# Pass 0 sends every fourth group through the high/low fp32r split, with a reserved low-part slot and renumbered split counters

A Trainium2 kernel in raw Bass, reviewed for correctness before it was run.

## The reference

~~~python
import numpy as np
import jax
import jax.numpy as jnp
def _softmax(x, axis=-1):
    return jax.nn.softmax(x, axis=axis)
def _gelu(x):
    return jax.nn.gelu(x, approximate=True)
def _silu(x):
    return jax.nn.silu(x)
def _sigmoid(x):
    return jax.nn.sigmoid(x)
def _layernorm(x, axis=-1, eps=1e-5):
    m = jnp.mean(x, axis=axis, keepdims=True)
    v = jnp.var(x, axis=axis, keepdims=True)
    return (x - m) / jnp.sqrt(v + eps)
def _scatter_add(tgt, idx, src, axis=0):
    return tgt.at[idx].add(src)
def _segment_sum(src, seg, n):
    return jax.ops.segment_sum(src, seg, n)
kernel_name = 'mk_adj_resnorm_d4_adj_128_875174'
def setup_inputs(seed: int = 0):
    np.random.seed(seed)
    _w = jnp.asarray
    def _rec_inputs():
        import jax
        import jax.numpy as jnp
        _gk = jax.random.key(seed)
        x = -0.000929 + 1 * jax.random.normal(jax.random.fold_in(_gk, 1), (8192, 128), jnp.float32)
        _a = jax.random.bernoulli(jax.random.fold_in(_gk, 2), 0.000976562, (8192, 8192))
        _a = jnp.logical_or(_a, jnp.eye(8192, dtype=bool))
        _af = _a.astype(jnp.float32)
        _af = _af * jax.random.uniform(jax.random.fold_in(_gk, 3), (8192, 8192), jnp.float32, 0.05, 1)
        adj = _af
        return x, adj
    x, adj = _rec_inputs()
    def _L0_gnn_setup():
        import jax, jax.numpy as jnp
        import numpy as np
        N = 8192
        H = 128
        key = jax.random.key(seed)
        k_x, k_A, k_W = jax.random.split(key, 3)
        x = jax.random.normal(k_x, (N, H), dtype=jnp.float32)
        A = jax.random.uniform(k_A, (N, N), dtype=jnp.float32)
        alpha = jnp.array([0.5], dtype=jnp.float32)
        bound = 1.0 / np.sqrt(H)
        W = jax.random.uniform(k_W, (H, H), dtype=jnp.float32, minval=-bound, maxval=bound)
        b = jnp.zeros((H,), dtype=jnp.float32)
        t = jnp.zeros((1,), dtype=jnp.float32)
        return {'t': t, 'x': x, 'A': A, 'alpha': alpha, 'W': W, 'b': b}
    _L0_gnn_all = _L0_gnn_setup()
    _L0_gnn_in = {k: v for k, v in _L0_gnn_all.items() if k in ('t', 'alpha', 'W', 'b', )}
    del _L0_gnn_all
    def _L1_gnn_setup():
        import jax, jax.numpy as jnp
        import numpy as np
        N, E, D = (8192, 8192, 128)
        key = jax.random.key(seed)
        k1, k2 = jax.random.split(key)
        X = jax.random.normal(k1, (N, D), dtype=jnp.float32)
        H = jax.random.uniform(k2, (N, E), dtype=jnp.float32)
        return {'X': X, 'H': H}
    _L1_gnn_all = _L1_gnn_setup()
    _L1_gnn_in = {k: v for k, v in _L1_gnn_all.items() if k in ()}
    del _L1_gnn_all
    def _L2_gnn_setup():
        import jax, jax.numpy as jnp
        import numpy as np
        N_NODES = 8192
        IN_FEATURES = 128
        OUT_FEATURES = 128
        key = jax.random.key(seed)
        k_x, k_adj, k_w, k_b = jax.random.split(key, 4)
        x = jax.random.normal(k_x, (N_NODES, IN_FEATURES), dtype=jnp.float32)
        adj = jax.random.uniform(k_adj, (N_NODES, N_NODES), dtype=jnp.float32)
        bound = 1.0 / np.sqrt(IN_FEATURES)
        W = jax.random.uniform(k_w, (OUT_FEATURES, IN_FEATURES), dtype=jnp.float32, minval=-bound, maxval=bound)
        b = jax.random.uniform(k_b, (OUT_FEATURES,), dtype=jnp.float32, minval=-bound, maxval=bound)
        return {'x': x, 'adj': adj, 'W': W, 'b': b}
    _L2_gnn_all = _L2_gnn_setup()
    _L2_gnn_in = {k: v for k, v in _L2_gnn_all.items() if k in ('W', 'b', )}
    del _L2_gnn_all
    def _L3_gnn_setup():
        import jax, jax.numpy as jnp
        import numpy as np
        N = 8192
        F_IN = 128
        F_OUT = 128
        key = jax.random.key(seed)
        k1, k2, k3, k4, k5 = jax.random.split(key, 5)
        x = jax.random.normal(k1, (N, F_IN), dtype=jnp.float32)
        adj = jax.random.uniform(k2, (N, N), dtype=jnp.float32)
        kernel = jax.random.normal(k3, (F_IN, F_OUT), dtype=jnp.float32) * 0.05
        bias = jax.random.normal(k4, (F_OUT,), dtype=jnp.float32) * 0.05
        beta = jax.random.uniform(k5, (N,), dtype=jnp.float32)
        return {'x': x, 'adj': adj, 'kernel': kernel, 'bias': bias, 'beta': beta}
    _L3_gnn_all = _L3_gnn_setup()
    _L3_gnn_in = {k: v for k, v in _L3_gnn_all.items() if k in ('kernel', 'bias', 'beta', )}
    del _L3_gnn_all
    return {
        "x": x,
        "adj": adj,
        "L0_gnn_t": _L0_gnn_in["t"],
        "L0_gnn_alpha": _L0_gnn_in["alpha"],
        "L0_gnn_W": _L0_gnn_in["W"],
        "L0_gnn_b": _L0_gnn_in["b"],
        "L2_gnn_W": _L2_gnn_in["W"],
        "L2_gnn_b": _L2_gnn_in["b"],
        "L3_gnn_kernel": _L3_gnn_in["kernel"],
        "L3_gnn_bias": _L3_gnn_in["bias"],
        "L3_gnn_beta": _L3_gnn_in["beta"],
    }
def reference(x, adj, L0_gnn_t, L0_gnn_alpha, L0_gnn_W, L0_gnn_b, L2_gnn_W, L2_gnn_b, L3_gnn_kernel, L3_gnn_bias, L3_gnn_beta):
    import jax
    import jax.numpy as jnp
    def _L0_gnn_ref(t, x, A, alpha, W, b):
        import jax, jax.numpy as jnp
        import numpy as np
        N = 8192
        H = 128
        a = alpha[0]
        A_prime = a * A
        diag = jnp.diagonal(A_prime) + (1.0 - a)
        A_prime = A_prime.at[jnp.arange(N), jnp.arange(N)].set(diag)
        out_degree = A_prime.sum(axis=1)
        inv_deg = jnp.where(out_degree == 0.0, 0.0, 1.0 / out_degree)
        x = inv_deg[:, None] * A_prime @ x
        x = x @ W.T + b
        return jax.nn.relu(x)
    def _L1_gnn_ref(X, H):
        import jax, jax.numpy as jnp
        import numpy as np
        N, E, D = (8192, 8192, 128)
        msg = jnp.matmul(H.T, X)
        inv_deg = 1.0 / H.sum(axis=0)
        inv_deg = jnp.where(jnp.isinf(inv_deg), 0.0, inv_deg)
        return msg * inv_deg[:, None]
    def _L2_gnn_ref(x, adj, W, b):
        import jax, jax.numpy as jnp
        import numpy as np
        N_NODES = 8192
        IN_FEATURES = 128
        OUT_FEATURES = 128
        rowsum = adj.sum(axis=1) + 1e-08
        d_inv_sqrt = rowsum ** (-0.5)
        adj_norm = d_inv_sqrt[:, None] * adj * d_inv_sqrt[None, :]
        out = adj_norm @ x
        out = out @ W.T + b
        return out
    def _L3_gnn_ref(x, adj, kernel, bias, beta):
        import jax, jax.numpy as jnp
        import numpy as np
        N = 8192
        F_IN = 128
        F_OUT = 128
        inv_deg = 1.0 / (jnp.sum(adj, axis=1) + beta)
        agg = adj @ x + beta[:, None] * x
        out = inv_deg[:, None] * agg @ kernel + bias
        return out
    x = _layernorm(x + _L0_gnn_ref(L0_gnn_t, x, adj, L0_gnn_alpha, L0_gnn_W, L0_gnn_b), axis=-1)
    x = _layernorm(x + _L1_gnn_ref(x, adj), axis=-1)
    x = _layernorm(x + _L2_gnn_ref(x, adj, L2_gnn_W, L2_gnn_b), axis=-1)
    x = _layernorm(x + _L3_gnn_ref(x, adj, L3_gnn_kernel, L3_gnn_bias, L3_gnn_beta), axis=-1)
    return x
_drawn_inputs = setup_inputs
def setup_inputs(seed=0):
    import zlib
    import numpy as np
    out = dict(_drawn_inputs(seed))
    spreads = {'L0_gnn_b': (0.0, 0.1)}
    factors = {}
    for name, (base, spread) in spreads.items():
        noise = np.random.default_rng([zlib.crc32(name.encode()), seed]).standard_normal(out[name].shape)
        drawn = base * np.exp(spread * noise) if base else spread * noise
        out[name] = jnp.asarray(drawn.astype(out[name].dtype))
    for name, factor in factors.items():
        out[name] = (out[name] * factor).astype(out[name].dtype)
    return out
~~~

## The kernel before

This version passed the check below.

~~~python
import concourse.bass as bass
from concourse import mybir
from contextlib import ExitStack
P = 128
N = 8192
D = 128
TILES = N // P
CHUNK = 512
CHUNKS = N // CHUNK
SUB = CHUNK // P
GT = 4
GROUPS = TILES // GT
GW = GT * CHUNK
PASSES = 4
PG = CHUNKS * GROUPS
RAW = 4
HI = 4
LO = 2
EPS_LN = 1e-5
EPS_DEG = 1e-8
FMAX = 3.4028234663852886e38
def build(nc, x_in, at_in, an_in, alpha_in, w0t_in, b0_in, w2t_in, b2_in, k3_in, b3_in, beta_in, ident_in, out):
    f32, f32r = mybir.dt.float32, mybir.dt.float32r
    ALU, ACT, AX = mybir.AluOpType, mybir.ActivationFunctionType, mybir.AxisListType
    ctx = ExitStack()
    with ctx:
        def sb(name, shape, dt=f32, stack=ctx):
            return stack.enter_context(nc.sbuf_tensor(name, shape, dt))
        def pb(name, shape):
            return ctx.enter_context(nc.psum_tensor(name, shape, f32))
        def sem(name):
            return ctx.enter_context(nc.semaphore(name))
        only_pass0 = ExitStack()
        xa = sb("xa", [P, TILES, D], stack=only_pass0)
        rowacc = sb("rowacc", [P, GW], stack=only_pass0)
        only_pass0.close()
        x_hi = sb("x_hi", [P, TILES, D], f32r)
        a_lo = sb("a_lo", [P, LO, GW], f32r)
        x_lo = sb("x_lo", [P, TILES, D], f32r)
        x = sb("x", [P, TILES, D])
        a_raw = sb("a_raw", [P, RAW, GW])
        a_hi = sb("a_hi", [P, HI, GW], f32r)
        rowfold = sb("rowfold", [P, CHUNK])
        agg = sb("agg", [P, CHUNK])
        t = sb("t", [P, SUB, D])
        own = sb("own", [P, SUB, D])
        w = {0: sb("w0", [P, D]), 2: sb("w2", [P, D]), 3: sb("w3", [P, D])}
        ident = sb("ident", [P, P])
        bias = {0: sb("b0", [P, SUB, D]), 2: sb("b2", [P, SUB, D]), 3: sb("b3", [P, SUB, D])}
        colpart = sb("colpart", [P, TILES, CHUNKS])
        rowsum = sb("rowsum", [P, TILES])
        beta = sb("beta", [P, TILES])
        inv = {p: sb(f"inv{p}", [P, TILES]) for p in range(PASSES)}
        tab = sb("tab", [P, TILES])
        tab2 = sb("tab2", [P, TILES])
        alpha = sb("alpha", [P, 1])
        rest = sb("rest", [P, 1])
        ones = sb("ones", [P, 1])
        deg = sb("deg", [P, SUB])
        degsafe = sb("degsafe", [P, SUB])
        degrec = sb("degrec", [P, SUB])
        total = sb("total", [P, SUB])
        negmean = sb("negmean", [P, SUB])
        sumsq = sb("sumsq", [P, SUB])
        var = sb("var", [P, SUB])
        rstd = sb("rstd", [P, SUB])
        minus_half = sb("minus_half", [P, TILES])
        squared = sb("squared", [P, SUB, D])
        acc = [pb("acc0", [P, CHUNK]), pb("acc1", [P, CHUNK])]
        z = pb("z", [P, SUB, D])
        rs = pb("rs", [P, CHUNK])
        junk = pb("junk", [P, GT, CHUNK])
        consts_in = sem("consts_in")
        x_in_q = [sem(f"x_in{q}") for q in range(4)]
        const_set = sem("const_set")
        xa_ready = sem("xa_ready")
        half_set = sem("half_set")
        raw_full = [sem(f"raw_full{s}") for s in range(RAW)]
        hi_ready = sem("hi_ready")
        lo_ready = sem("lo_ready")
        pe_done = sem("pe_done")
        row_added = sem("row_added")
        col_added = sem("col_added")
        halved = sem("halved")
        fold_ready = sem("fold_ready")
        rs_ready = sem("rs_ready")
        rs_copied = sem("rs_copied")
        deg_step = sem("deg_step")
        inv0_ready = sem("inv0_ready")
        tab_step = sem("tab_step")
        tabs_ready = sem("tabs_ready")
        dis_ready = sem("dis_ready")
        own_ready = sem("own_ready")
        own_used = sem("own_used")
        acc_copied = sem("acc_copied")
        z_ready = sem("z_ready")
        z_scaled = sem("z_scaled")
        biased = sem("biased")
        t_ready = sem("t_ready")
        total_ready = sem("total_ready")
        mean_ready = sem("mean_ready")
        sq_ready = sem("sq_ready")
        var_ready = sem("var_ready")
        rstd_ready = sem("rstd_ready")
        x_ready = sem("x_ready")
        xhi_ready = sem("xhi_ready")
        xlo_ready = sem("xlo_ready")
        out_done = sem("out_done")
        block = ctx.enter_context(nc.Block())
        def chunk_loop(eng, p, body):
            body(p, 0, 0, 0, True, False)
            body(p, 1, SUB, 1, False, False)
            with eng.Fori(1, CHUNKS // 2 - 1) as i:
                body(p, i * 2, i * (2 * SUB), 0, False, False)
                body(p, i * 2 + 1, i * (2 * SUB) + SUB, 1, False, False)
            body(p, CHUNKS - 2, TILES - 2 * SUB, 0, False, False)
            body(p, CHUNKS - 1, TILES - SUB, 1, False, True)
        def n_biased(p, c):
            return c + 1 + CHUNKS * {0: 0, 2: 1, 3: 2}[p]
        def n_own(p, c):
            return c + 1 + CHUNKS * {0: 0, 3: 1}[p]
        def raw_wait(p, c, g):
            return c * (16 * GROUPS // RAW) + 16 * (p * PG // RAW + g // RAW + 1)
        @block.sync
        def _(sp):
            for dst, src in ((alpha, alpha_in.partition_broadcast(P)), (ident, ident_in), (w[0], w0t_in), (w[2], w2t_in),
                             (w[3], k3_in), (beta, beta_in)):
                sp.dma_start(dst[:, :], src).then_inc(consts_in, 16)
            for p, src in ((0, b0_in), (2, b2_in), (3, b3_in)):
                for s in range(SUB):
                    sp.dma_start(bias[p][:, s, :], src.partition_broadcast(P)).then_inc(consts_in, 16)
            q = TILES // 4
            for k in range(4):
                sp.dma_start(x[:, k * q:(k + 1) * q, :], x_in[:, k * q:(k + 1) * q, :]).then_inc(x_in_q[k], 16)
            def load(src, g, s):
                sp.dma_start(a_raw[:, s, :], src[bass.ds(g, 1), :, :].rearrange("a p n -> (a p) n")).then_inc(raw_full[s], 16)
            def registers_first(g, *counts):
                sp.lower_val(g * (P * GW) * 4)
                for count in counts:
                    sp.lower_val(count)
            for s in range(RAW):
                load(at_in, s, s)
            with sp.Fori(1, PG // RAW) as i:
                for s in range(RAW):
                    used = i * RAW + (s - RAW + 1)
                    tiles_used = i * (RAW * GT) + (s - RAW + 1) * GT
                    registers_first(i * RAW + s, used, tiles_used)
                    sp.wait_ge(pe_done, used)
                    sp.wait_ge(row_added, used)
                    sp.wait_ge(col_added, tiles_used)
                    load(at_in, i * RAW + s, s)
            for s in range(RAW):
                sp.wait_ge(pe_done, PG + s - RAW + 1)
                sp.wait_ge(row_added, PG + s - RAW + 1)
                sp.wait_ge(col_added, (PG + s - RAW + 1) * GT)
                load(an_in, s, s)
            for p, src in ((1, an_in), (2, at_in), (3, at_in)):
                with sp.Fori(1 if p == 1 else 0, PG // RAW) as i:
                    for s in range(RAW):
                        used = i * RAW + ((p - 1) * PG + s - RAW + 1)
                        registers_first(i * RAW + s, used)
                        sp.wait_ge(lo_ready, used)
                        load(src, i * RAW + s, s)
        @block.tensor
        def _(pe):
            pe.wait_ge(consts_in, 16 * 18)
            pe.wait_ge(const_set, 2)
            def messages(p, n, par):
                pe.wait_ge(acc_copied, n)
                if not isinstance(n, int) or n > 1:
                    pe.wait_ge(z_scaled, n - 1)
                for s in range(SUB):
                    part = agg[:, s * P:(s + 1) * P]
                    if p == 1:
                        last = nc.tensor.transpose(z[:, s, :], part, ident[:, :])
                    else:
                        last = nc.tensor.matmul(z[:, s, :], part, w[p][:, :], start=True, stop=True)
                last.then_inc(z_ready, 1)
            def row_sums(n):
                pe.wait_ge(fold_ready, n)
                if not isinstance(n, int) or n > 1:
                    pe.wait_ge(rs_copied, n - 1)
                for s in range(SUB):
                    last = nc.tensor.matmul(rs[:, s:s + 1], rowfold[:, s * P:(s + 1) * P], ones[:, :], start=True, stop=True)
                last.then_inc(rs_ready, 1)
            def body(p, c, tile0, par, first, last_chunk):
                n = c + p * CHUNKS
                if not (p == 0 and first) and not (p == 0 and par == 1 and isinstance(c, int) and c == 1):
                    pe.wait_ge(acc_copied, n - 1)
                for g in range(GROUPS):
                    if g == 2 and not (p == 0 and first):
                        before = p - 1 if first else p
                        if before == 0:
                            row_sums(n)
                        messages(before, n, 1 - par)
                    if g == 12 and p in (0, 3):
                        pe.wait_ge(own_ready, n_own(p, c))
                        for s in range(SUB):
                            last = nc.tensor.matmul(acc[par][:, s * P:(s + 1) * P], own[:, s, :], ident[:, :], start=False, stop=False)
                        last.then_inc(own_used, 1)
                    G = (p * PG + g) if p else g
                    if p == 0:
                        if first and g % (GROUPS // 4) == 0:
                            pe.wait_ge(xa_ready, g // (GROUPS // 4) + 1)
                        pe.wait_ge(raw_full[g % RAW], raw_wait(p, c, g))
                        for k in range(GT):
                            last = nc.tensor.matmul(acc[par][:, :], xa[:, g * GT + k, :], a_raw[:, g % RAW, k * CHUNK:(k + 1) * CHUNK],
                                                    start=(g == 0 and k == 0), stop=(g == GROUPS - 1 and k == GT - 1))
                    else:
                        if first:
                            pe.wait_ge(xhi_ready, (p - 1) * GROUPS + g + 1)
                            pe.wait_ge(xlo_ready, (p - 1) * GROUPS + g + 1)
                        pe.wait_ge(hi_ready, c * GROUPS + ((p - 1) * PG + g + 1))
                        for k in range(GT):
                            mov = a_hi[:, g % HI, k * CHUNK:(k + 1) * CHUNK]
                            nc.tensor.matmul(acc[par][:, :], x_hi[:, g * GT + k, :], mov, start=(g == 0 and k == 0), stop=False)
                            nc.tensor.matmul(acc[par][:, :], x_lo[:, g * GT + k, :], mov, start=False, stop=False)
                        pe.wait_ge(lo_ready, c * GROUPS + ((p - 1) * PG + g + 1))
                        for k in range(GT):
                            last = nc.tensor.matmul(acc[par][:, :], x_hi[:, g * GT + k, :], a_lo[:, g % LO, k * CHUNK:(k + 1) * CHUNK],
                                                    start=False, stop=(g == GROUPS - 1 and k == GT - 1))
                    last.then_inc(pe_done, 1)
            for p in range(PASSES):
                chunk_loop(pe, p, body)
            messages(PASSES - 1, PASSES * CHUNKS, 1)
        @block.scalar
        def _(act):
            def copy_acc(n, par):
                act.wait_ge(pe_done, n * GROUPS)
                if not isinstance(n, int) or n > 1:
                    act.wait_ge(z_ready, n - 1)
                nc.scalar.activation(agg[:, :], acc[par][:, :], ACT.Copy).then_inc(acc_copied, 1)
            def scale_z(p, n, tile0):
                act.wait_ge(z_ready, n)
                if p == 0:
                    act.wait_ge(inv0_ready, n)
                if not isinstance(n, int) or n > 1:
                    act.wait_ge(x_ready, n - 1)
                for s in range(SUB):
                    last = nc.scalar.activation(t[:, s, :], z[:, s, :], ACT.Copy, scale=inv[p][:, bass.ds(tile0 + s, 1)])
                last.then_inc(z_scaled, 1)
            def squares(n):
                act.wait_ge(mean_ready, n)
                if not isinstance(n, int) or n > 1:
                    act.wait_ge(var_ready, n - 1)
                    act.wait_ge(sq_ready, n - 1)
                for s in range(SUB):
                    last = nc.scalar.activation(squared[:, s, :], t[:, s, :], ACT.Square, bias=negmean[:, s:s + 1],
                                                accum_out=sumsq[:, s:s + 1])
                last.then_inc(sq_ready, 1)
            def x_high(p, q):
                act.wait_ge(pe_done, p * PG + (CHUNKS - 1) * GROUPS + q + 1)
                act.wait_ge(x_ready, p * CHUNKS + q + 1)
                if p == 1:
                    for s in range(SUB):
                        k = q * SUB + s
                        last = nc.scalar.activation(x_hi[:, k, :], x[:, k, :], ACT.Copy, scale=inv[2][:, k:k + 1])
                else:
                    last = nc.scalar.activation(x_hi[:, q * SUB:(q + 1) * SUB, :], x[:, q * SUB:(q + 1) * SUB, :], ACT.Copy)
                last.then_inc(xhi_ready, 1)
            def store(n, tile0):
                act.wait_ge(x_ready, n)
                act.dma_start(out[:, bass.ds(tile0, SUB), :], x[:, bass.ds(tile0, SUB), :]).then_inc(out_done, 16)
            def epilogue(p, n, tile0, par, g):
                if g == 3:
                    copy_acc(n, par)
                if g == 6:
                    scale_z(p, n, tile0)
                if g == 8:
                    squares(n)
                if g == 13 and p == PASSES - 1:
                    store(n, tile0)
            def body(p, c, tile0, par, first, last_chunk):
                n = c + p * CHUNKS
                for g in range(GROUPS):
                    if not (p == 0 and first):
                        before = p - 1 if first else p
                        epilogue(before, n, TILES - SUB if first else tile0 - SUB, 1 - par, g)
                    if last_chunk and p < PASSES - 1 and g >= 4:
                        x_high(p, g - 4)
                    if first and p > 0 and g < 3:
                        x_high(p - 1, GROUPS - 4 + g)
                    if first and p > 0 and g == 13:
                        x_high(p - 1, GROUPS - 1)
                    act.wait_ge(raw_full[g % RAW], raw_wait(p, c, g))
                    if p == 0:
                        for k in range(GT):
                            tile = g * GT + k
                            if not (first and g == 0):
                                act.wait_ge(col_added, c * TILES + (tile - GT + 1))
                            nc.scalar.activation(junk[:, k, :], a_raw[:, g % RAW, k * CHUNK:(k + 1) * CHUNK], ACT.Copy,
                                                 accum_out=colpart[:, tile, bass.ds(c, 1)]).then_inc(col_added, 1)
                    else:
                        if not (p == 1 and first and g < HI):
                            act.wait_ge(pe_done, c * GROUPS + (p * PG + g - HI + 1))
                        nc.scalar.activation(a_hi[:, g % HI, :], a_raw[:, g % RAW, :], ACT.Copy).then_inc(hi_ready, 1)
            act.wait_ge(consts_in, 16 * 18)
            for p in range(PASSES):
                chunk_loop(act, p, body)
            for g in range(GROUPS):
                epilogue(PASSES - 1, PASSES * CHUNKS, TILES - SUB, 1, g)
            act.wait_ge(out_done, 16 * CHUNKS)
        @block.gpsimd
        def _(pool):
            nc.gpsimd.memset(minus_half[:, :], -0.5).then_inc(half_set, 1)
            pool.wait_ge(half_set, 1)
            def inv_std(n):
                pool.wait_ge(var_ready, n)
                nc.gpsimd.tensor_tensor(rstd[:, :], var[:, :], minus_half[:, 0:SUB], ALU.pow).then_inc(rstd_ready, 1)
            with pool.Fori(1, CHUNKS + 1) as n:
                inv_std(n)
            pool.wait_ge(tabs_ready, 1)
            nc.gpsimd.tensor_tensor(inv[2][:, :], tab2[:, :], minus_half[:, :], ALU.pow).then_inc(dis_ready, 1)
            with pool.Fori(CHUNKS + 1, PASSES * CHUNKS + 1) as n:
                inv_std(n)
        @block.vector
        def _(dve):
            nc.vector.memset(ones[:, :], 1.0).then_inc(const_set, 1)
            dve.wait_ge(consts_in, 16 * 18)
            nc.vector.tensor_scalar(rest[:, :], alpha[:, :], -1.0, 1.0, ALU.mult, ALU.add).then_inc(const_set, 1)
            q = TILES // 4
            for k in range(4):
                dve.wait_ge(x_in_q[k], 16)
                nc.vector.tensor_scalar(xa[:, k * q:(k + 1) * q, :], x[:, k * q:(k + 1) * q, :], alpha[:, :], None, ALU.mult).then_inc(xa_ready, 1)
            dve.wait_ge(const_set, 2)
            def degrees(n, tile0):
                dve.wait_ge(rs_ready, n)
                nc.vector.tensor_copy(rowsum[:, bass.ds(tile0, SUB)], rs[:, 0:SUB])
                nc.vector.tensor_scalar(deg[:, :], rs[:, 0:SUB], alpha[:, :], rest[:, :], ALU.mult, ALU.add).then_inc(rs_copied, 1)
                dve.wait_ge(rs_copied, n)
                nc.vector.scalar_tensor_tensor(degsafe[:, :], deg[:, :], 0.0, deg[:, :], ALU.is_equal, ALU.add).then_inc(deg_step, 1)
                dve.wait_ge(deg_step, n * 2 - 1)
                nc.vector.reciprocal(degrec[:, :], degsafe[:, :]).then_inc(deg_step, 1)
                dve.wait_ge(deg_step, n * 2)
                nc.vector.scalar_tensor_tensor(inv[0][:, bass.ds(tile0, SUB)], deg[:, :], 0.0, degrec[:, :], ALU.not_equal, ALU.mult).then_inc(inv0_ready, 1)
            def tables():
                dve.wait_ge(col_added, PG * GT)
                dve.wait_ge(rs_copied, CHUNKS)
                nc.vector.tensor_reduce(tab[:, :], colpart[:, :, :], AX.X, ALU.add).then_inc(tab_step, 1)
                dve.wait_ge(tab_step, 1)
                nc.vector.reciprocal(inv[1][:, :], tab[:, :]).then_inc(tab_step, 1)
                dve.wait_ge(tab_step, 2)
                nc.vector.tensor_scalar(tab[:, :], inv[1][:, :], FMAX, -FMAX, ALU.min, ALU.max).then_inc(tab_step, 1)
                dve.wait_ge(tab_step, 3)
                nc.vector.scalar_tensor_tensor(tab2[:, :], tab[:, :], FMAX, tab[:, :], ALU.is_lt, ALU.mult).then_inc(tab_step, 1)
                dve.wait_ge(tab_step, 4)
                nc.vector.scalar_tensor_tensor(inv[1][:, :], tab2[:, :], -FMAX, tab2[:, :], ALU.is_gt, ALU.mult).then_inc(tab_step, 1)
                nc.vector.tensor_tensor(tab[:, :], rowsum[:, :], beta[:, :], ALU.add).then_inc(tab_step, 1)
                dve.wait_ge(tab_step, 6)
                nc.vector.reciprocal(inv[3][:, :], tab[:, :]).then_inc(tab_step, 1)
                nc.vector.tensor_scalar(tab2[:, :], rowsum[:, :], EPS_DEG, None, ALU.add).then_inc(tab_step, 1)
                dve.wait_ge(tab_step, 8)
                nc.vector.tensor_copy(tab[:, 0:1], tab[:, 0:1]).then_inc(tabs_ready, 1)
            def add_message(p, n, c, tile0):
                xt = x[:, bass.ds(tile0, SUB), :]
                dve.wait_ge(z_scaled, n)
                if p == 1:
                    nc.vector.tensor_tensor(t[:, :, :], t[:, :, :], xt, ALU.add).then_inc(t_ready, 1)
                else:
                    nc.vector.tensor_tensor(t[:, :, :], t[:, :, :], bias[p][:, :, :], ALU.add).then_inc(biased, 1)
                    dve.wait_ge(biased, n_biased(p, c))
                    if p == 0:
                        nc.vector.scalar_tensor_tensor(t[:, :, :], t[:, :, :], 0.0, xt, ALU.max, ALU.add).then_inc(t_ready, 1)
                    else:
                        nc.vector.tensor_tensor(t[:, :, :], t[:, :, :], xt, ALU.add).then_inc(t_ready, 1)
                dve.wait_ge(t_ready, n)
                nc.vector.tensor_reduce(total[:, :], t[:, :, :], AX.X, ALU.add).then_inc(total_ready, 1)
                dve.wait_ge(total_ready, n)
                nc.vector.tensor_scalar(negmean[:, :], total[:, :], -1.0 / D, None, ALU.mult).then_inc(mean_ready, 1)
            def variance(n):
                dve.wait_ge(sq_ready, n)
                nc.vector.tensor_scalar(var[:, :], sumsq[:, :], 1.0 / D, EPS_LN, ALU.mult, ALU.add).then_inc(var_ready, 1)
            def normalise(n, tile0):
                dve.wait_ge(rstd_ready, n)
                for s in range(SUB):
                    last = nc.vector.tensor_scalar(x[:, bass.ds(tile0 + s, 1), :], t[:, s, :], negmean[:, s:s + 1], rstd[:, s:s + 1],
                                                   ALU.add, ALU.mult)
                last.then_inc(x_ready, 1)
            def own_share(p, c, tile0):
                m = n_own(p, c)
                if not isinstance(m, int) or m > 1:
                    dve.wait_ge(own_used, m - 1)
                if p == 0:
                    last = nc.vector.tensor_scalar(own[:, :, :], x[:, bass.ds(tile0, SUB), :], rest[:, :], None, ALU.mult)
                else:
                    for s in range(SUB):
                        last = nc.vector.tensor_scalar(own[:, s, :], x[:, bass.ds(tile0 + s, 1), :], beta[:, bass.ds(tile0 + s, 1)], None, ALU.mult)
                last.then_inc(own_ready, 1)
            def x_low(p, k0):
                dve.wait_ge(xhi_ready, p * CHUNKS + k0 + 1)
                if p == 1:
                    for s in range(SUB):
                        k = k0 * SUB + s
                        last = nc.vector.scalar_tensor_tensor(x_lo[:, k, :], x[:, k, :], inv[2][:, k:k + 1], x_hi[:, k, :].bitcast(f32),
                                                              ALU.mult, ALU.subtract)
                else:
                    r = slice(k0 * SUB, (k0 + 1) * SUB)
                    last = nc.vector.tensor_tensor(x_lo[:, r, :], x[:, r, :], x_hi[:, r, :].bitcast(f32), ALU.subtract)
                last.then_inc(xlo_ready, 1)
            def epilogue(p, n, c, tile0, g):
                if g == 4 and p == 0:
                    degrees(n, tile0)
                if g == 7:
                    add_message(p, n, c, tile0)
                if g == 9:
                    variance(n)
                if g == 10:
                    normalise(n, tile0)
            def body(p, c, tile0, par, first, last_chunk):
                n = c + p * CHUNKS
                for g in range(GROUPS):
                    if not (p == 0 and first):
                        if first:
                            epilogue(p - 1, n, CHUNKS - 1, TILES - SUB, g)
                        else:
                            epilogue(p, n, c - 1, tile0 - SUB, g)
                    if g == 5 and p in (0, 3):
                        own_share(p, c, tile0)
                    if p == 1 and first and g == 12:
                        tables()
                    if last_chunk and p < PASSES - 1 and g >= 4:
                        x_low(p, g - 4)
                    if first and p > 0 and g < 3:
                        x_low(p - 1, GROUPS - 4 + g)
                    if first and p > 0 and g == 13:
                        x_low(p - 1, GROUPS - 1)
                    if p == 0:
                        dve.wait_ge(raw_full[g % RAW], raw_wait(p, c, g))
                        if not (first and g == 0):
                            dve.wait_ge(row_added, c * GROUPS + g)
                        if g == 0:
                            if not first:
                                dve.wait_ge(fold_ready, c)
                            nc.vector.tensor_copy(rowacc[:, :], a_raw[:, g % RAW, :]).then_inc(row_added, 1)
                        else:
                            nc.vector.tensor_tensor(rowacc[:, :], rowacc[:, :], a_raw[:, g % RAW, :], ALU.add).then_inc(row_added, 1)
                    else:
                        if p == 1 and first and g == 0:
                            dve.wait_ge(fold_ready, CHUNKS)
                        dve.wait_ge(hi_ready, c * GROUPS + ((p - 1) * PG + g + 1))
                        if not (p == 1 and first and g < LO):
                            dve.wait_ge(pe_done, c * GROUPS + (p * PG + g - LO + 1))
                        nc.vector.tensor_tensor(a_lo[:, g % LO, :], a_raw[:, g % RAW, :], a_hi[:, g % HI, :].bitcast(f32), ALU.subtract).then_inc(lo_ready, 1)
                if p == 0:
                    dve.wait_ge(row_added, (c + 1) * GROUPS)
                    nc.vector.tensor_tensor(rowacc[:, 0:GW // 2], rowacc[:, 0:GW // 2], rowacc[:, GW // 2:GW], ALU.add).then_inc(halved, 1)
                    dve.wait_ge(halved, c + 1)
                    if not first:
                        dve.wait_ge(rs_ready, c)
                    nc.vector.tensor_tensor(rowfold[:, :], rowacc[:, 0:CHUNK], rowacc[:, CHUNK:2 * CHUNK], ALU.add).then_inc(fold_ready, 1)
            for p in range(PASSES):
                chunk_loop(dve, p, body)
            for g in range(GROUPS):
                epilogue(PASSES - 1, PASSES * CHUNKS, CHUNKS - 1, TILES - SUB, g)
def kernel(x, adj, L0_gnn_t, L0_gnn_alpha, L0_gnn_W, L0_gnn_b, L2_gnn_W, L2_gnn_b, L3_gnn_kernel, L3_gnn_bias, L3_gnn_beta):
    import numpy as np
    import concourse.bacc as bacc
    from concourse.bass_utils import run_bass_kernel_spmd
    def stream(m):
        m = m.reshape(GROUPS, GT, P, CHUNKS, CHUNK).transpose(3, 0, 2, 1, 4)
        return np.ascontiguousarray(m).reshape(PG, P, GW)
    def rows_on_partitions(v):
        return np.ascontiguousarray(v.reshape(TILES, P, -1).transpose(1, 0, 2))
    adj = np.asarray(adj)
    arrays = {
        "x_in": rows_on_partitions(np.asarray(x)),
        "at_in": stream(adj.T),
        "an_in": stream(adj),
        "alpha_in": np.ascontiguousarray(L0_gnn_alpha),
        "w0t_in": np.ascontiguousarray(np.asarray(L0_gnn_W).T),
        "b0_in": np.ascontiguousarray(L0_gnn_b),
        "w2t_in": np.ascontiguousarray(np.asarray(L2_gnn_W).T),
        "b2_in": np.ascontiguousarray(L2_gnn_b),
        "k3_in": np.ascontiguousarray(L3_gnn_kernel),
        "b3_in": np.ascontiguousarray(L3_gnn_bias),
        "beta_in": rows_on_partitions(np.asarray(L3_gnn_beta)).reshape(P, TILES),
        "ident_in": np.eye(P, dtype=np.float32),
    }
    nc = bacc.Bacc("TRN2", target_bir_lowering=False, num_devices=1)
    ins = [nc.dram_tensor(k, v.shape, mybir.dt.from_np(v.dtype), kind="ExternalInput").ap() for k, v in arrays.items()]
    out = nc.dram_tensor("out", (P, TILES, D), mybir.dt.float32, kind="ExternalOutput").ap()
    build(nc, *ins, out)
    r = run_bass_kernel_spmd(nc, [arrays], core_ids=[0])
    return np.ascontiguousarray(np.asarray(r.results[0]["out"]).transpose(1, 0, 2)).reshape(N, D)
~~~

## The change

Pass 0 multiplied in plain fp32 for every group because ScalarE and VectorE are also busy there with the column and row sums. The change sends one group in `SPLIT0 = 4` through the same fp32r high/low scheme as the later passes, to take some matmul work off TensorE. The scaled features of those groups are prepared directly in `x_hi` and `x_lo`. A placeholder moves `rowacc` so that slot 0 of `a_lo` is free during pass 0, and `n_split` renumbers the `hi_ready` and `lo_ready` counts.

~~~diff
--- before.py
+++ after.py
@@ -15,8 +15,9 @@
 PG = CHUNKS * GROUPS
 RAW = 4
 HI = 4
 LO = 2
+SPLIT0 = 4
 EPS_LN = 1e-5
 EPS_DEG = 1e-8
 FMAX = 3.4028234663852886e38
 def build(nc, x_in, at_in, an_in, alpha_in, w0t_in, b0_in, w2t_in, b2_in, k3_in, b3_in, beta_in, ident_in, out):
@@ -31,8 +32,9 @@
         def sem(name):
             return ctx.enter_context(nc.semaphore(name))
         only_pass0 = ExitStack()
         xa = sb("xa", [P, TILES, D], stack=only_pass0)
+        sb("lo_of_pass0", [P, GW], stack=only_pass0)
         rowacc = sb("rowacc", [P, GW], stack=only_pass0)
         only_pass0.close()
         x_hi = sb("x_hi", [P, TILES, D], f32r)
         a_lo = sb("a_lo", [P, LO, GW], f32r)
@@ -73,8 +75,9 @@
         consts_in = sem("consts_in")
         x_in_q = [sem(f"x_in{q}") for q in range(4)]
         const_set = sem("const_set")
         xa_ready = sem("xa_ready")
+        xa_hi_ready = sem("xa_hi_ready")
         half_set = sem("half_set")
         raw_full = [sem(f"raw_full{s}") for s in range(RAW)]
         hi_ready = sem("hi_ready")
         lo_ready = sem("lo_ready")
@@ -118,8 +121,16 @@
         def n_biased(p, c):
             return c + 1 + CHUNKS * {0: 0, 2: 1, 3: 2}[p]
         def n_own(p, c):
             return c + 1 + CHUNKS * {0: 0, 3: 1}[p]
+        def split(p, g):
+            return p > 0 or g % SPLIT0 == SPLIT0 - 1
+        def n_split(p, c, g):
+            if p == 0:
+                return c * (GROUPS // SPLIT0) + (g // SPLIT0 + 1)
+            return c * GROUPS + (PG // SPLIT0 + (p - 1) * PG + g + 1)
+        def lo_slot(p, g):
+            return 0 if p == 0 else g % LO
         def raw_wait(p, c, g):
             return c * (16 * GROUPS // RAW) + 16 * (p * PG // RAW + g // RAW + 1)
         @block.sync
         def _(sp):
@@ -156,9 +167,9 @@
                 load(an_in, s, s)
             for p, src in ((1, an_in), (2, at_in), (3, at_in)):
                 with sp.Fori(1 if p == 1 else 0, PG // RAW) as i:
                     for s in range(RAW):
-                        used = i * RAW + ((p - 1) * PG + s - RAW + 1)
+                        used = i * RAW + (PG // SPLIT0 + (p - 1) * PG + s - RAW + 1)
                         registers_first(i * RAW + s, used)
                         sp.wait_ge(lo_ready, used)
                         load(src, i * RAW + s, s)
         @block.tensor
@@ -198,27 +209,27 @@
                         for s in range(SUB):
                             last = nc.tensor.matmul(acc[par][:, s * P:(s + 1) * P], own[:, s, :], ident[:, :], start=False, stop=False)
                         last.then_inc(own_used, 1)
                     G = (p * PG + g) if p else g
-                    if p == 0:
-                        if first and g % (GROUPS // 4) == 0:
-                            pe.wait_ge(xa_ready, g // (GROUPS // 4) + 1)
+                    if p == 0 and first and g % (GROUPS // 4) == 0:
+                        pe.wait_ge(xa_ready, g // (GROUPS // 4) + 1)
+                    if not split(p, g):
                         pe.wait_ge(raw_full[g % RAW], raw_wait(p, c, g))
                         for k in range(GT):
                             last = nc.tensor.matmul(acc[par][:, :], xa[:, g * GT + k, :], a_raw[:, g % RAW, k * CHUNK:(k + 1) * CHUNK],
                                                     start=(g == 0 and k == 0), stop=(g == GROUPS - 1 and k == GT - 1))
                     else:
-                        if first:
+                        if first and p > 0:
                             pe.wait_ge(xhi_ready, (p - 1) * GROUPS + g + 1)
                             pe.wait_ge(xlo_ready, (p - 1) * GROUPS + g + 1)
-                        pe.wait_ge(hi_ready, c * GROUPS + ((p - 1) * PG + g + 1))
+                        pe.wait_ge(hi_ready, n_split(p, c, g))
                         for k in range(GT):
                             mov = a_hi[:, g % HI, k * CHUNK:(k + 1) * CHUNK]
                             nc.tensor.matmul(acc[par][:, :], x_hi[:, g * GT + k, :], mov, start=(g == 0 and k == 0), stop=False)
                             nc.tensor.matmul(acc[par][:, :], x_lo[:, g * GT + k, :], mov, start=False, stop=False)
-                        pe.wait_ge(lo_ready, c * GROUPS + ((p - 1) * PG + g + 1))
+                        pe.wait_ge(lo_ready, n_split(p, c, g))
                         for k in range(GT):
-                            last = nc.tensor.matmul(acc[par][:, :], x_hi[:, g * GT + k, :], a_lo[:, g % LO, k * CHUNK:(k + 1) * CHUNK],
+                            last = nc.tensor.matmul(acc[par][:, :], x_hi[:, g * GT + k, :], a_lo[:, lo_slot(p, g), k * CHUNK:(k + 1) * CHUNK],
                                                     start=False, stop=(g == GROUPS - 1 and k == GT - 1))
                     last.then_inc(pe_done, 1)
             for p in range(PASSES):
                 chunk_loop(pe, p, body)
@@ -282,19 +293,19 @@
                         x_high(p - 1, GROUPS - 4 + g)
                     if first and p > 0 and g == 13:
                         x_high(p - 1, GROUPS - 1)
                     act.wait_ge(raw_full[g % RAW], raw_wait(p, c, g))
+                    if split(p, g):
+                        if not (p == 0 and first and g < HI):
+                            act.wait_ge(pe_done, c * GROUPS + (p * PG + g - HI + 1))
+                        nc.scalar.activation(a_hi[:, g % HI, :], a_raw[:, g % RAW, :], ACT.Copy).then_inc(hi_ready, 1)
                     if p == 0:
                         for k in range(GT):
                             tile = g * GT + k
                             if not (first and g == 0):
                                 act.wait_ge(col_added, c * TILES + (tile - GT + 1))
                             nc.scalar.activation(junk[:, k, :], a_raw[:, g % RAW, k * CHUNK:(k + 1) * CHUNK], ACT.Copy,
                                                  accum_out=colpart[:, tile, bass.ds(c, 1)]).then_inc(col_added, 1)
-                    else:
-                        if not (p == 1 and first and g < HI):
-                            act.wait_ge(pe_done, c * GROUPS + (p * PG + g - HI + 1))
-                        nc.scalar.activation(a_hi[:, g % HI, :], a_raw[:, g % RAW, :], ACT.Copy).then_inc(hi_ready, 1)
             act.wait_ge(consts_in, 16 * 18)
             for p in range(PASSES):
                 chunk_loop(act, p, body)
             for g in range(GROUPS):
@@ -317,12 +328,20 @@
         def _(dve):
             nc.vector.memset(ones[:, :], 1.0).then_inc(const_set, 1)
             dve.wait_ge(consts_in, 16 * 18)
             nc.vector.tensor_scalar(rest[:, :], alpha[:, :], -1.0, 1.0, ALU.mult, ALU.add).then_inc(const_set, 1)
-            q = TILES // 4
             for k in range(4):
                 dve.wait_ge(x_in_q[k], 16)
-                nc.vector.tensor_scalar(xa[:, k * q:(k + 1) * q, :], x[:, k * q:(k + 1) * q, :], alpha[:, :], None, ALU.mult).then_inc(xa_ready, 1)
+                for g in range(k * GROUPS // 4, (k + 1) * GROUPS // 4):
+                    r = slice(g * GT, (g + 1) * GT)
+                    if split(0, g):
+                        nc.vector.tensor_scalar(x_hi[:, r, :], x[:, r, :], alpha[:, :], None, ALU.mult).then_inc(xa_hi_ready, 1)
+                        dve.wait_ge(xa_hi_ready, g // SPLIT0 + 1)
+                        last = nc.vector.scalar_tensor_tensor(x_lo[:, r, :], x[:, r, :], alpha[:, :], x_hi[:, r, :].bitcast(f32),
+                                                              ALU.mult, ALU.subtract)
+                    else:
+                        last = nc.vector.tensor_scalar(xa[:, r, :], x[:, r, :], alpha[:, :], None, ALU.mult)
+                last.then_inc(xa_ready, 1)
             dve.wait_ge(const_set, 2)
             def degrees(n, tile0):
                 dve.wait_ge(rs_ready, n)
                 nc.vector.tensor_copy(rowsum[:, bass.ds(tile0, SUB)], rs[:, 0:SUB])
@@ -423,8 +442,20 @@
                     if first and p > 0 and g < 3:
                         x_low(p - 1, GROUPS - 4 + g)
                     if first and p > 0 and g == 13:
                         x_low(p - 1, GROUPS - 1)
+                    if split(p, g):
+                        if p == 1 and first and g == 0:
+                            dve.wait_ge(fold_ready, CHUNKS)
+                        dve.wait_ge(hi_ready, n_split(p, c, g))
+                        if p == 0:
+                            if not (first and g < SPLIT0):
+                                dve.wait_ge(pe_done, c * GROUPS + (g - SPLIT0 + 1))
+                        else:
+                            back = 1 if p == 1 and first and g == 0 else LO
+                            dve.wait_ge(pe_done, c * GROUPS + (p * PG + g - back + 1))
+                        nc.vector.tensor_tensor(a_lo[:, lo_slot(p, g), :], a_raw[:, g % RAW, :], a_hi[:, g % HI, :].bitcast(f32),
+                                                ALU.subtract).then_inc(lo_ready, 1)
                     if p == 0:
                         dve.wait_ge(raw_full[g % RAW], raw_wait(p, c, g))
                         if not (first and g == 0):
                             dve.wait_ge(row_added, c * GROUPS + g)
@@ -433,15 +464,8 @@
                                 dve.wait_ge(fold_ready, c)
                             nc.vector.tensor_copy(rowacc[:, :], a_raw[:, g % RAW, :]).then_inc(row_added, 1)
                         else:
                             nc.vector.tensor_tensor(rowacc[:, :], rowacc[:, :], a_raw[:, g % RAW, :], ALU.add).then_inc(row_added, 1)
-                    else:
-                        if p == 1 and first and g == 0:
-                            dve.wait_ge(fold_ready, CHUNKS)
-                        dve.wait_ge(hi_ready, c * GROUPS + ((p - 1) * PG + g + 1))
-                        if not (p == 1 and first and g < LO):
-                            dve.wait_ge(pe_done, c * GROUPS + (p * PG + g - LO + 1))
-                        nc.vector.tensor_tensor(a_lo[:, g % LO, :], a_raw[:, g % RAW, :], a_hi[:, g % HI, :].bitcast(f32), ALU.subtract).then_inc(lo_ready, 1)
                 if p == 0:
                     dve.wait_ge(row_added, (c + 1) * GROUPS)
                     nc.vector.tensor_tensor(rowacc[:, 0:GW // 2], rowacc[:, 0:GW // 2], rowacc[:, GW // 2:GW], ALU.add).then_inc(halved, 1)
                     dve.wait_ge(halved, c + 1)
~~~

## The check

The check is the build for the chip, then a run in the instruction-level simulator with its race detector on. The run must end, and the outputs must be finite and agree with the reference within bounds. The ways it can end:

A. it passes
B. a data race: two accesses to the same memory (SBUF, PSUM or DRAM) that nothing orders, a PSUM bank conflict among them
C. a semaphore race: a wait that different increments can meet, or an increment or clear that is not ordered with a wait and can change what the wait sees
D. deadlock or hang: instructions wait on each other for ever, whether the build finds the cycle, the simulator stops, or the run times out
E. NaN or inf turns up in an output or on the way
F. wrong values: finite, but they differ from the reference by more than the check allows
G. a read of memory that was never written or still holds another tile's data, or an access out of bounds
H. the build refuses the kernel: no space, an operand or instruction that the hardware rules do not allow, or a check of the builder such as low-precision accumulation
I. the chip stops the program with an error

## The review, before the run

**SBUF overlay.** Per partition, `xa` takes 0–32 KiB, `lo_of_pass0` 32–40 and `rowacc` 40–48. After `only_pass0.close()`, `x_hi` takes 0–32 and `a_lo` 32–48.
- Slot 0 of `a_lo` is exactly the placeholder, and slot 1 is exactly `rowacc`. Pass 0 uses only slot 0 (`lo_slot`), so `rowacc` is untouched.
- `xa` and `x_hi` have the same layout. Split groups 3, 7, 11 and 15 live in `x_hi` and the others in `xa`, so the slices are disjoint. `x_lo` starts at 48 KiB and overlaps nothing.

**Preparation.**
- Block k covers tiles 16k..16k+15, which are groups 4k..4k+3, behind `x_in_q[k]`.
- The `x_lo` instruction reads `x_hi` after `wait_ge(xa_hi_ready, g // SPLIT0 + 1)`, with counts 1..4. A same-engine read-after-write needs that semaphore (the Trainium skill, "VectorE: DVE Perf Modes").
- The last group of each block is split, so `xa_ready` sits on the final `x_lo` write. PE waits for it at g = 0, 4, 8, 12, before any use in the block.

**Counts.** Pass 0 makes 16 × 4 = 64 increments of `hi_ready` and of `lo_ready`.
- `n_split(0, c, g)` is 4c + g//4 + 1, which ends at 64. Pass 1 starts at `PG // SPLIT0 + 1` = 65.
- SP's pass 1 reload of group j waits for `lo_ready` ≥ 64 + j − 3, so group j−4 has been consumed. Passes 2 and 3 add 256 each. `pe_done` still rises once per group.

**`a_hi`.** Pass 0 uses only slot 3.
- Its rewrite at g waits for `pe_done` ≥ 16c + g − 3, so group g−4 is complete. PE's completion also implies VectorE's read, because PE waits for `lo_ready`.
- Pass 1, g = 3 waits for 256, which covers group 255 in slot 3.

**`a_lo`.**
- Pass 0 waits for group g−4: g = 3 of a later chunk waits for 16c, and g = 7 of the first waits for 4.
- The handover is the place deserving least trust, since group 255 used slot 0 and pass 1 group 0 rewrites it. The ordinary distance `LO` would allow 255. `back = 1` makes the wait 256, which is right.
- Group 1 rewrites slot 1 over `rowacc`. `fold_ready >= CHUNKS`, waited at g = 0, covers the last fold.

**`a_raw`.** VectorE's subtraction has no direct `raw_full` wait in the split branch, but `hi_ready` follows ScalarE's wait on it. SP's pass 0 refill waits for `pe_done`, which follows both split reads, plus `row_added` and `col_added`.

**`x_hi`/`x_lo` rewrite for pass 1.** `x_high(0, q)` waits for group q of chunk 15 on PE. `x_low` follows `xhi_ready`. Both therefore follow pass 0's reads of `xa`, `x_hi` and `x_lo`.

**Deadlock.**
- Within a chunk, PE at g = 2 needs ScalarE's `copy_acc` at g = 3, which comes before that group's split. PE group 3 then needs ScalarE g = 3 and VectorE g = 3, and neither waits beyond the previous chunk.
- VectorE's `degrees` at g = 4 needs only PE's `row_sums` at g = 2. ScalarE's `scale_z` at g = 6 follows it.
- In chunk 15, `x_high(0, 3)` at g = 7 needs PE group 3, which needs only the g = 3 splits.
- At pass 1, VectorE g = 0 waits for 256. PE's group 255 needs only `lo_ready` 64, already produced. PE's g = 2 needs `copy_acc` at ScalarE g = 3, whose earlier waits are 253, 254 and 255. No cycle.

**PSUM and numerics.** `start` stays on the fp32 matmul of group 0, and `stop` falls on the split group 15. Pass 3 already mixed fp32 `own` matmuls with fp32r ones in one accumulation. Dropping only low × low is what passes 1–3 already do. `x_hi` and `x_lo` are written as f32r by VectorE, and x·alpha is exact at alpha 0.5. PSUM still holds 8 banks.

**Remaining doubts.** These are the builder's view of a `tensor_scalar` with an f32r output, and register use for the extra count expressions. Similar VectorE f32r writes and similar loop expressions already built.

Chances: A 88%, B 4%, C 1%, D 2%, E 0.5%, F 2%, G 0.5%, H 2%, I 0%.

Forecast: A

## The result

The version passed the check.

## Which parts matter

Each of these was run through the same check:

- the change without its part at lines 210 to 220 (from `if first:`) of the kernel before: was refused by the build ("ValueError: I-318: sem-ge-imm wait on semaphore #140 (xhi_ready) compares with -12, which the hardware reads as unsigned 4294967284. A wait value must be between 0 and 2147483647. /   line 507, in kernel: r = run_bass_kernel_spmd(nc, [arrays], core_ids=[0])")
- the change without its part at lines 286 to 296 (from `if p == 0:`) of the kernel before: deadlocked ("DeadlockException: Deadlock detected! / simulate(): machine quiescent with 31 timeline(s) still parked — deadlock: /   core 0 I-135: parked on SemWait { wait: SyncWait { sync_type: semaphore, id: 115, ant_name: Some("pe_done"), wait_mode: sem_ge_reg, wait_value: None, wait_reg: Some("SP_tmp_83") }, receive_overhead_ns: 0 }")
- the change without its part at lines 321 to 443 (from `q = TILES // 4`) of the kernel before: read memory that it had not written, or went out of bounds ("RuntimeError: Attempt to read data for sbuf tensor x_hi (id: 9) accessed memory that's potentially conflicting with /   - xa (line 29, ")

## Why

The full version passed, so its orderings, counts and numbers held in this check. Three runs, each with one part left out, failed, so it needs those three parts. The rest below is read from the code.

**Preparation of `x_hi` and `x_lo`.** `split(0, g)` picks groups 3, 7, 11 and 15, and for those PE reads `x_hi` and `x_lo` instead of `xa`. The new VectorE preparation writes exactly those slices, with `x_lo` behind `dve.wait_ge(xa_hi_ready, g // SPLIT0 + 1)`.
- With all the VectorE edits taken out, the run stopped on a read of `x_hi` "potentially conflicting with xa". The first `x_hi` read in code order is then PE's in group 3, over bytes that `xa` had filled.
- That run also lost VectorE's pass 0 `a_lo` writes, but it ended before their absence could show.

**ScalarE's part.** In pass 0, `if split(p, g):` lets ScalarE write `a_hi` and raise `hi_ready`. Without it the run deadlocked with SP parked on `pe_done`. Counted out in code order:
- PE's group 3 waits for `hi_ready` 1, so `pe_done` stops at 3.
- SP's first loop trip (i = 1), at s = 3, waits for `pe_done` 4 before it refills slot 3.
- ScalarE's group 7 waits for that refill.
- The only `hi_ready` increments left lie in passes 1 to 3, after group 7 in ScalarE's program.

So PE waits for ScalarE, ScalarE for SP, and SP for PE.

**PE's guard.** `if first and p > 0:` keeps the `xhi_ready` wait out of pass 0. With the old `if first:`, group 3 asks for (0 − 1) × 16 + 3 + 1 = −12. The build refused exactly that value. The same part also held the new counts and `lo_slot`, and that run says nothing of those.

**Renumbering.** Pass 0 raises `hi_ready` and `lo_ready` 64 times each. `n_split` therefore starts pass 1 at 65, and SP adds `PG // SPLIT0` to its refill count. Without that term SP's waits would be 64 too low, and it could refill a slot still being split. Not run.

**Shared bytes.** `sb("lo_of_pass0", [P, GW], stack=only_pass0)` puts `rowacc` under slot 1 of `a_lo`, and pass 0 uses slot 0 only. Without the placeholder, slot 0 would lie on `rowacc` and the low parts would overwrite the running row sums. Not run.

**Handover to pass 1.** Group 255 reads slot 0 of `a_lo`, and pass 1's group 0 rewrites it. `back = 1` makes the wait 256. `LO` would make it 255, which does not cover group 255's read. Not run. Group 1 waits for 256 anyway. It writes slot 1 over `rowacc`, after `dve.wait_ge(fold_ready, CHUNKS)`.

**Refill of `a_raw`.** SP's pass 0 refill did not change. PE waits for `hi_ready` and `lo_ready` before a split group raises `pe_done`, so the existing wait covers both new readers.

**Numbers.** `start` stays on group 0's fp32 matmul and `stop` falls on group 15's split. Only low × low is dropped, as in the later passes. The pass shows the error is within the bound, but not by what margin. No timing is shown, so the gain on TensorE is not settled.

## On a chip

A simulator pass leaves open how the chip rounds fp32r operands, and whether fp32 and fp32r matmuls mixed in one accumulation give the same sums there; nothing shown settles either. The accumulation flags themselves rest on firmer ground: the code keeps `start` on the first matmul of each chunk, as the Trainium skill's page "PSUM — Partial Sum Buffer" requires.

## The review in hindsight

The forecast A was right. One step it rested on was the pass 1 handover, named as deserving least trust and closed with numbers: "`back = 1` makes the wait 256, which is right." The count of 64 pass 0 increments, with pass 1 starting at 65, closed the renumbering in the same way.

The left-out runs bear on what the review traced for the preparation and for `hi_ready`: that the split groups live in `x_hi`, and that PE and VectorE depend on ScalarE's split in pass 0. It did not mention the `p > 0` guard on the `xhi_ready` wait, which one run showed to be needed. The guard stands correctly in the code, so the forecast lost nothing. The two remaining doubts, a `tensor_scalar` with an fp32r output and register use for the extra count expressions, were answered when the build accepted the kernel.

## What to carry to other kernels

When a pipeline stage is opened to an earlier phase, check every formula that assumed a later one: here a wait left at `if first:` became −12 and the build refused it. Check also that each engine got its share of the new branch, since a consumer whose producer still starts in a later phase deadlocked. Where buffers are overlaid, confirm that the new consumer's slices are written under the name it reads; a run without that preparation stopped on the conflicting tensor.
